# A change to a kernel

A Trainium2 kernel in raw Bass. Each change is traced through the code before it is run; then its result is given, and at the end why.

## The inputs

From the reference program:

~~~python
kernel_name = 'mk_conv_attn_hybrid_d4_conv_nchw1024_r2_6c6211'
~~~

The reference program's inputs, by name, type and shape:

~~~text
x: float32 [1, 512, 32, 32]
L0_conv_log_A: float32 [32]
L0_conv_dt_w: float32 [1, 32]
L0_conv_dt_b: float32 [1]
L0_conv_ln_w: float32 [32, 32]
L0_conv_ln_b: float32 [32, 32]
L1_conv_log_A: float32 [32]
L1_conv_w_dt: float32 [1, 32]
L1_conv_b_dt: float32 [1]
L2_attn_ln_w: float32 [2, 512]
L2_attn_ln_b: float32 [2, 512]
L2_attn_in_proj_w: float32 [2, 2144, 512]
L2_attn_conv_w: float32 [2, 1088, 4]
L2_attn_conv_b: float32 [2, 1088]
L2_attn_dt_bias: float32 [2, 32]
L2_attn_A_log: float32 [2, 32]
L2_attn_D: float32 [2, 32]
L2_attn_rms_w: float32 [2, 1024]
L2_attn_out_proj_w: float32 [2, 512, 1024]
L2_ffn_weight: float32 [512, 512]
L3_attn_norm_w: float32 [512]
L3_attn_in_proj_w: float32 [2308, 512]
L3_attn_in_proj_b: float32 [2308]
L3_attn_A_log: float32 [4]
L3_attn_D: float32 [4]
L3_attn_dt_bias: float32 [4]
L3_attn_out_proj_w: float32 [512, 1024]
L3_attn_out_proj_b: float32 [512]
L3_ffn_gate_w: float32 [8, 512]
L3_ffn_w1: float32 [8, 512, 2048]
L3_ffn_b1: float32 [8, 2048]
L3_ffn_w2: float32 [8, 2048, 512]
L3_ffn_b2: float32 [8, 512]
~~~

## The kernel

This version passes the check below. Parts that the changes do not touch are left out, as marked.

~~~python
from contextlib import ExitStack
import numpy as np
import concourse.bass as bass
from concourse import mybir
P = 128
F32 = mybir.dt.float32
F16 = mybir.dt.float16
U32 = mybir.dt.uint32
ACT = mybir.ActivationFunctionType
ALU = mybir.AluOpType
AX = mybir.AxisListType
ds = bass.ds
SEQ, SIDE = 512, 32
TOK = SIDE * SIDE
TT = TOK // P
D = 512
KD = D // P
GROUPS = 32
DI = 1024
JD = DI // P
NS = 32
H2 = 32
LAYERS = 2
TAPS = 4
# ... lines 25 to 30 stand in the diff
        self.nc, self.ctx, self.ins, self.out = nc, ctx, ins, out
        self.stage_end = self.sem("stage_end")
        self.stage_sems = None
        self.t = self.sb("t_res", [P, TT, D])
        self.stats = self.sb("t_stats", [P, TT, 6])
        self.ident = self.sb("ident", [P, P])
        self.tri = self.sb("tri", [P, P])
        self.after = self.sb("after", [P, P])
        self.after16 = self.sb("after16", [P, P], F16)
        self.tri16 = self.sb("tri16", [P, P], F16)
        self.ones = self.sb("ones", [P, P])
        self.sel16 = self.sb("sel16", [H2, JD, P], F16)
# ... lines 43 to 47 left out
    def sb(self, name, shape, dt=F32, ctx=None):
        return (ctx or self.ctx).enter_context(self.nc.sbuf_tensor(name, shape, dt))
    def sem(self, name, ctx=None):
        return (ctx or self.ctx).enter_context(self.nc.semaphore(name))
    def stage_sem(self, name, used):
        used.append(self.sem(name, self.stage_sems))
# ... lines 54 to 59 left out
    def zero_tables(self, e, zero):
        e.memset(zero[:], 0.0).then_inc(self.zero_set, 1)
        e.wait_ge(self.zero_set, 1)
        e.dma_start(self.xs_dram[0:FILLED * P, :].rearrange("(b p) f -> p b f", p=P),
                    zero[:].unsqueeze(1).to_broadcast([P, FILLED, D])).then_inc(self.zero_out, 16)
        e.dma_start(self.ys_dram[TOPK * TT * P:(FILLED - 2) * P, :].rearrange("(b p) f -> p b f", p=P),
                    zero[:].unsqueeze(1).to_broadcast([P, FILLED - 2 - TOPK * TT, D])).then_inc(self.zero_out, 16)
    def apart(self, e):
        e.sem_inc(self.passed, 1)
# ... lines 69 to 77 left out
def stage_l01(core, ps):
    nc, ins, t = core.nc, core.ins, core.t
    cx = ExitStack()
    sb = lambda n, s, d=F32: core.sb(n, s, d, cx)
# ... lines 82 to 108 left out
    dec_hi, dec_lo = sb("dec_hi01", [H2, D], F16), sb("dec_lo01", [H2, D], F16)
# ... lines 110 to 115 left out
    par_in = sem("par01_in")
    dve_own = sem("dve_own01")
    act_own = sem("act_own01")
# ... lines 119 to 145 left out
    def sp(e):
        for j in range(KD):
            e.dma_start(xcm[:, j, :], ins["x_cm"][j * P:(j + 1) * P, :]).then_inc(x_cm_in, 16)
        for dst, name in ((selT, "c_selT"), (g16, "c_g16"), (onesn, "c_onesn"), (lnw, "ln2d_w"), (lnb, "ln2d_b"),
                          (dtw, "dt_w01"), (dtb, "dt_b01"), (loga, "log_A01")):
            e.dma_start(dst[:], ins[name]).then_inc(par_in, 16)
        core.load_consts(e)
        e.dma_start(t[:], ins["x_tm"].rearrange("(i p) f -> p i f", p=P)).then_inc(x_tm_in, 16)
    def dve(e):
        own = Chain(e, dve_own)
# ... lines 156 to 176 left out
        own(e.scalar_tensor_tensor(out=sh[:], in0=mv[:, :, 0], scalar=-1.0, in1=rc[:], op0=ALU.mult, op1=ALU.mult))
        for j in range(KD):
            e.tensor_scalar(xcm[:, j, :], xcm[:, j, :], rc[:, j:j + 1], sh[:, j:j + 1], ALU.mult, ALU.add).then_inc(x_hat, 1)
        e.wait_ge(par_in, PAR)
# ... lines 181 to 188 left out
        for i in range(TT):
            e.tensor_tensor(grp(xn[:, i, :]), grp(t[:, i, :]), per_group(mg), ALU.subtract).then_inc(centred, 1)
# ... lines 191 to 202 left out
    def scans(e, l):
# ... lines 204 to 208 left out
        e.tensor_tensor(dec_lo[:], dec[:], dec_hi[:], ALU.subtract).then_inc(dec_low, 1)
# ... lines 210 to 226 left out
    def act(e):
        own = Chain(e, act_own)
# ... lines 229 to 231 left out
        e.wait_ge(par_in, PAR)
# ... lines 233 to 256 left out
    def pe(e):
        e.wait_ge(par_in, PAR)
# ... lines 259 to 296 left out
MB_DPROJ = 2 * DI + 2 * NS + H2
# ... lines 298 to 303 left out
def stage_mamba(core, ps):
    nc, ins, t = core.nc, core.ins, core.t
    cx = ExitStack()
    sb = lambda n, s, d=F32: core.sb("mb_" + n, s, d, cx)
# ... lines 308 to 315 left out
    raw = [ring[:, b * MB_DPROJ:(b + 1) * MB_DPROJ] for b in range(2)]
# ... lines 317 to 327 left out
    E = sb("E", [P, MB_ER * 512])
# ... lines 329 to 338 left out
    S = sb("S", [NS, DI])
# ... lines 340 to 345 left out
    dve_own, act_own, pool_own = sem("dve_own"), sem("act_own"), sem("pool_own")
    layer_open = sem("layer_open")
    ring_free = sem("ring_free")
    par_in = sem("par_in")
    raw_in = [sem(f"raw_in{b}") for b in range(2)]
    w_hi, w_lo = sem("w_hi"), sem("w_lo")
    var_done, sd_done = sem("var_done"), sem("sd_done")
    un_done, turned, uf_done, uhi_done, ulo_done = (sem(n) for n in ("un_done", "turned", "uf_done", "uhi_done", "ulo_done"))
# ... lines 354 to 382 left out
    def sp(e):
        e.dma_start(kept, t[:]).then_inc(t_kept, 16)
        with e.Fori(0, LAYERS) as l:
            e.wait_ge(ring_free, l + 1)
            for n in range(MB_PIECES):
                if n == 2:
                    e.wait_ge(layer_open, l + 1)
                    e.dma_start(par[:], ins["m_par"][l, :, :]).then_inc(par_in, 16)
                if n >= 2:
                    e.wait_ge(w_hi, l * MB_PIECES + n - 1)
                    e.wait_ge(w_lo, l * MB_PIECES + n - 1)
                if n < KD:
                    e.dma_start(raw[n % 2], W_IN[l, n * P:(n + 1) * P, :]).then_inc(raw_in[n % 2], 16)
# ... lines 396 to 401 left out
    def dve(e):
        own = Chain(e, dve_own)
        def aggregate():
# ... lines 405 to 407 left out
            e.tensor_scalar(rstd[:], mv[:, :, 1], MB_EPS, None, ALU.add).then_inc(var_done, 1)
        def lower(l, n):
            e.wait_ge(w_hi, l * MB_PIECES + (n + 1))
            if n < KD:
                e.tensor_tensor(wi_lo[:, n, :], raw[n % 2], wi_hi[:, n, :], ALU.subtract).then_inc(w_lo, 1)
            else:
                for q in range(4):
                    j = 4 * (n - KD) + q
                    x = e.scalar_tensor_tensor(out=wo_lo[:, j, :], in0=raw[n % 2][:, q * D:(q + 1) * D],
                                               scalar=par[:, MB_RMSW + j:MB_RMSW + j + 1], in1=wo_hi[:, j, :],
                                               op0=ALU.mult, op1=ALU.subtract)
                x.then_inc(w_lo, 1)
        def split_u(l, i):
# ... lines 421 to 426 left out
            e.tensor_tensor(u_lo[:, :, i * P:(i + 1) * P], v, hi, ALU.subtract).then_inc(ulo_done, 1)
# ... lines 428 to 432 left out
        e.wait_ge(sd_done, 1)
# ... lines 434 to 441 left out
        e.tensor_scalar(rstd[:], mv[:, :, 1], MB_EPS, None, ALU.add).then_inc(var_done, 1)
        e.wait_ge(var_done, 2)
        e.tensor_copy(rv[:], mv[:, 0, 0:1]).then_inc(layer_open, 1)
        start = own.n
        with e.Fori(0, LAYERS) as l:
# ... lines 447 to 449 left out
            e.wait_ge(sd_done, l + 2)
            own(e.reciprocal(rstd[:], rstd[:]))
            for i in range(TT):
                e.tensor_scalar(un[:, i, :], h[:, i, :], mv[:, i, 0:1], rstd[:, i:i + 1], ALU.subtract, ALU.mult)\
                    .then_inc(un_done, 1)
            lower(l, 0)
            lower(l, 1)
            e.wait_ge(par_in, (l + 1) * 16)
# ... lines 458 to 473 left out
            e.tensor_tensor(la[:], dt[:], nega[:].unsqueeze(1).to_broadcast([P, TT, H2]), ALU.mult).then_inc(la_done, 1)
            e.wait_ge(la_done, l + 1)
            own(e.tensor_copy(la_hi[:], la[:]))
            e.tensor_tensor(la_lo[:], la[:], la_hi[:], ALU.subtract).then_inc(split_la, 1)
# ... lines 478 to 515 left out
            def lower_y(g):
                e.wait_ge(yhi_done, g + 1)
                e.tensor_tensor(y_lo[:], y, y_hi[:], ALU.subtract).then_inc(ylo_done, 1)
# ... lines 519 to 599 left out
    def act(e):
        own = Chain(e, act_own)
        def upper(l, n):
            e.wait_ge(raw_in[n % 2], l * (MB_PIECES // 2 * 16) + (n // 2 + 1) * 16)
            if n < KD:
                e.activation(wi_hi[:, n, :], raw[n % 2], ACT.Copy).then_inc(w_hi, 1)
            else:
                for q in range(4):
                    j = 4 * (n - KD) + q
                    x = e.activation(wo_hi[:, j, :], raw[n % 2][:, q * D:(q + 1) * D], ACT.Copy,
                                     scale=par[:, MB_RMSW + j:MB_RMSW + j + 1])
                x.then_inc(w_hi, 1)
# ... lines 612 to 917 left out
def stage_ffn(core, ps):
    nc, ins, t = core.nc, core.ins, core.t
    cx = ExitStack()
    sb = lambda n, s, d=F32: core.sb("f_" + n, s, d, cx)
# ... lines 922 to 934 left out
    amax, tscale, inv, mult = (sb(n, [P, TT]) for n in ("amax", "tscale", "inv", "mult"))
# ... lines 936 to 940 left out
    dve_own = sem("dve_own")
    var_done, sd_done, magic_set = sem("var_done"), sem("sd_done"), sem("magic_set")
    tern_done, wsc_done = sem("tern_done"), sem("wsc_done")
    w_tr, w_ev, wsc_mm = sem("w_tr"), sem("w_ev"), sem("wsc_mm")
    un_done, turned, hi_done, lo_done = (sem(n) for n in ("un_done", "turned", "hi_done", "lo_done"))
    h_mm, qa_done, q_done, q_tr, q_ev, o_mm, o_done, t_done = (
        sem(n) for n in ("h_mm", "qa_done", "q_done", "q_tr", "q_ev", "o_mm", "o_done", "t_done"))
# ... lines 948 to 955 left out
    def dve(e):
        own = Chain(e, dve_own)
# ... lines 958 to 960 left out
        e.tensor_scalar(rstd[:], mv[:, :, 1], 1e-5, None, ALU.add).then_inc(var_done, 1)
# ... lines 962 to 966 left out
        e.wait_ge(sd_done, 1)
        own(e.reciprocal(rstd[:], rstd[:]))
        def weights(j):
            e.tensor_scalar(diag[:, j, :], core.ident[:], scale[:, j:j + 1], None, ALU.mult)
            own(e.tensor_scalar(low[:, j, :], wn[:, j, :], nhalf[:, j:j + 1], None, ALU.is_lt))
            e.scalar_tensor_tensor(out=tern[:, j, :], in0=wn[:, j, :], scalar=half[:, j:j + 1], in1=low[:, j, :],
                                   op0=ALU.is_gt, op1=ALU.subtract).then_inc(tern_done, 1)
        def normalise(i):
            if i >= 2:
                e.wait_ge(turned, i - 1)
            e.tensor_scalar(un[:, i % 2, :], t[:, i, :], mv[:, i, 0:1], rstd[:, i:i + 1], ALU.subtract, ALU.mult)\
                .then_inc(un_done, 1)
# ... lines 979 to 981 left out
        def low_part(i):
# ... lines 983 to 985 left out
            e.tensor_tensor(u_lo[:, i % 2, :], ps[:, i % 2, :], u_hi[:, i % 2, :], ALU.subtract).then_inc(lo_done, 1)
# ... lines 987 to 1000 left out
        def update(i):
# ... lines 1002 to 1004 left out
            if i >= 2:
                e.wait_ge(t_done, i - 1)
            e.scalar_tensor_tensor(out=upd[:, i % 2, :], in0=ps[:, 6 + i % 2, :], scalar=tscale[:, i:i + 1],
                                   in1=wscale[:], op0=ALU.mult, op1=ALU.mult).then_inc(o_done, 1)
        def statistics(i):
            e.wait_ge(t_done, i + 1)
            e.bn_stats(core.stats[:, i, :], t[:, i, :])
        rounds((0, normalise), (1, low_part), (2, quantise), (3, update), (4, statistics))
    def act(e):
        e.wait_ge(var_done, 1)
        e.activation(rstd[:], rstd[:], ACT.Sqrt).then_inc(sd_done, 1)
# ... lines 1016 to 1033 left out
    def pool(e):
        e.memset(minus_magic[:], -FF_MAGIC).then_inc(magic_set, 1)
        for i in range(TT):
            e.wait_ge(o_done, i + 1)
            e.tensor_tensor(t[:, i, :], t[:, i, :], upd[:, i % 2, :], ALU.add).then_inc(t_done, 1)
    def pe(e):
        def turn(i):
            e.wait_ge(un_done, i + 1)
# ... lines 1042 to 1088 left out
AT_DPROJ = 2 * DI + AT_HN + 2 * AT_HN * NS
AT_CX, AT_CDT, AT_CBC = DI, 2 * DI, 2 * DI + AT_HN
AT_PIECES = 6
AT_RAWS = 4
def stage_l3(core, ps):
    nc, ins, t = core.nc, core.ins, core.t
    cx = ExitStack()
    sb = lambda n, s, d=F32: core.sb("ab_" + n, s, d, cx)
# ... lines 1097 to 1101 left out
    raw = [sb(f"raw{b}", [P, AT_DPROJ]) for b in range(AT_RAWS)]
# ... lines 1103 to 1115 left out
    E, gm, M = sb("E", [P, AT_HN, P]), sb("gm", [P, AT_HN, P]), sb("M", [P, AT_HN, P])
    xs, xdt, xe, dx = (sb(n, [P, DI]) for n in ("xs", "xdt", "xe", "dx"))
    zt, th, sz, y1, y = (sb(n, [P, DI]) for n in ("zt", "th", "sz", "y1", "y"))
    S = sb("S", [NS, DI])
    yT_hi, yT_lo = sb("yT_hi", [P, DI], F16), sb("yT_lo", [P, DI], F16)
    dve_own, act_own = sem("dve_own"), sem("act_own")
    par_in, rstd_done = sem("par_in"), sem("rstd_done")
# ... lines 1123 to 1132 left out
     xe_done, dx_done, y2_done, y3_done, y_done, yt_mm, yhi_done, ylo_done, out_mm, t_done) = (s[n] for n in names)
# ... lines 1134 to 1145 left out
    def sp_ahead(e):
        e.dma_start(nw[:], ins["a_nw"]).then_inc(nw_in, 16)
        for n in range(KD):
            e.dma_start(raw[n][:], ins["a_in_w"][n * P:(n + 1) * P, :]).then_inc(raw_in[n], 16)
    def sp(e):
        for dst, name in zip((inb, outb, alog, dpar, dtb), PARS):
            e.dma_start(dst[:], ins[name].partition_broadcast(P)).then_inc(par_in, 16)
        for n in range(KD, AT_PIECES):
            e.wait_ge(w_hi, n - AT_RAWS + 1)
            e.wait_ge(w_lo, n - AT_RAWS + 1)
# ... lines 1156 to 1158 left out
        e.wait_ge(w_hi, AT_PIECES)
        e.wait_ge(w_lo, AT_PIECES)
    PAR = 16 * len(PARS)
    def dve(e):
        own = Chain(e, dve_own)
# ... lines 1164 to 1166 left out
        e.tensor_scalar(rstd[:], mv[:, :, 1], AT_LN_EPS, None, ALU.add).then_inc(var_done, 1)
        e.wait_ge(sd_done, 1)
# ... lines 1169 to 1171 left out
        e.tensor_scalar(r2[:], v2[:], AT_RMS_EPS, None, ALU.add).then_inc(var_done, 1)
        e.wait_ge(sd_done, 2)
# ... lines 1174 to 1182 left out
        e.wait_ge(par_in, PAR)
# ... lines 1184 to 1190 left out
        own(e.scalar_tensor_tensor(out=dt[:], in0=dtx[:], scalar=0.0, in1=dtl[:], op0=ALU.max, op1=ALU.add))
        e.wait_ge(nega_done, 1)
        e.tensor_tensor(la[:], dt[:], nega[:].unsqueeze(1).to_broadcast([P, TT, AT_HN]), ALU.mult).then_inc(la_done, 1)
# ... lines 1194 to 1225 left out
        def statistics(i, g):
            e.wait_ge(t_done, g + 1)
            core.apart(e)
            e.bn_stats(core.stats[:, i, :], t[:, i, :])
        def body(i, first, last):
            g = i
            e.wait_ge(g_mm, g + 1)
            e.tensor_tensor(gm[:], ps[:, 6, :].rearrange("p (h t) -> p h t", h=AT_HN),
                            core.tri[:].unsqueeze(1).to_broadcast([P, AT_HN, P]), ALU.mult).then_inc(gm_done, 1)
# ... lines 1235 to 1252 left out
            e.tensor_tensor(yT_lo[:], two(2, 4), yT_hi[:], ALU.subtract).then_inc(ylo_done, 1)
# ... lines 1254 to 1264 left out
            e.scalar_tensor_tensor(out=t[:, i, :], in0=ps[:, 0, :], scalar=0.5, in1=t[:, i, :], op0=ALU.mult,
                                   op1=ALU.add).then_inc(t_done, 1)
# ... lines 1267 to 1269 left out
    def upper(e, n):
        e.wait_ge(raw_in[n % AT_RAWS], (n // AT_RAWS + 1) * 16)
        if n < KD:
            e.activation(wi_hi[:, n, :], raw[n % AT_RAWS][:], ACT.Copy, scale=nw[:, n:n + 1]).then_inc(w_hi, 1)
        else:
            j = 4 * (n - KD)
            e.activation(wo_hi[:, j:j + 4, :], raw[n % AT_RAWS][:, 0:4 * D].rearrange("p (j f) -> p j f", j=4), ACT.Copy)\
                .then_inc(w_hi, 1)
    def lower(e, n):
        e.wait_ge(w_hi, n + 1)
        if n < KD:
            e.scalar_tensor_tensor(out=wi_lo[:, n, :], in0=raw[n % AT_RAWS][:], scalar=nw[:, n:n + 1], in1=wi_hi[:, n, :],
                                   op0=ALU.mult, op1=ALU.subtract).then_inc(w_lo, 1)
        else:
            j = 4 * (n - KD)
            e.tensor_tensor(wo_lo[:, j:j + 4, :], raw[n % AT_RAWS][:, 0:4 * D].rearrange("p (j f) -> p j f", j=4),
                            wo_hi[:, j:j + 4, :], ALU.subtract).then_inc(w_lo, 1)
    def low_part(e, i):
        e.wait_ge(hi_done, i + 1)
        e.tensor_tensor(u_lo[:, :, i * P:(i + 1) * P], ps[:, i % 4, :].rearrange("p (k c) -> p k c", k=KD),
                        u_hi[:, :, i * P:(i + 1) * P], ALU.subtract).then_inc(lo_done, 1)
    def act(e):
        own = Chain(e, act_own)
        e.wait_ge(nw_in, 16)
        e.wait_ge(var_done, 1)
        e.activation(rstd[:], rstd[:], ACT.Sqrt).then_inc(sd_done, 1)
        e.wait_ge(var_done, 2)
        e.activation(r2[:], r2[:], ACT.Sqrt).then_inc(sd_done, 1)
        upper(e, 0)
        e.wait_ge(rstd_done, 1)
        def normalise(i):
            if i >= 2:
                e.wait_ge(turned, i - 1)
            e.activation(un[:, i % 2, :], t[:, i, :], ACT.Identity, bias=shift[:, i:i + 1], scale=rstd[:, i:i + 1])\
                .then_inc(un_done, 1)
# ... lines 1305 to 1315 left out
        e.wait_ge(par_in, PAR)
# ... lines 1317 to 1342 left out
    def pool(e):
        e.memset(S[:], 0.0).then_inc(zeroed, 1)
        e.wait_ge(zeroed, 1)
        e.wait_ge(un_done, TT)
        e.wait_ge(par_in, PAR)
        e.tensor_tensor(t[:], t[:], outb[:].unsqueeze(1).to_broadcast([P, TT, D]), ALU.add).then_inc(bias_added, 1)
# ... lines 1349 to 1363 left out
    def pe(e):
        for i in range(TT):
            e.wait_ge(un_done, i + 1)
# ... lines 1367 to 1371 left out
        e.wait_ge(w_lo, KD)
# ... lines 1373 to 1379 left out
        def project(i, out, col, width):
            for k in range(KD):
                for m, (a, b) in enumerate(((u_hi, wi_hi), (u_hi, wi_lo), (u_lo, wi_hi))):
                    x = e.matmul(out, a[:, k, ds(i * P, P)], b[:, k, col:col + width],
# ... lines 1384 to 1403 left out
        def body(i, first, last):
            g = i
            e.wait_ge(bc_done, g + 1)
            if first:
# ... lines 1408 to 1438 left out
            if not last:
# ... lines 1440 to 1447 left out
            if not last:
                project_z(i + 1, 1)
            e.wait_ge(ylo_done, g + 1)
            if not first:
                e.wait_ge(t_done, g)
# ... lines 1453 to 1457 left out
            if not last:
# ... lines 1459 to 1461 left out
EX_F = 2048
EX_FB = EX_F // P
EX_GB = 4
EX_FG = EX_FB // EX_GB
EX_PIECES = 8
EX_MAGIC = 1.5 * 2.0 ** 23
EX_LN_EPS = 1e-5
# ... lines 1469 to 1491 stand in the diff
    topi, topf = sb("topi", [P, TT, E], U32), sb("topf", [P, TT, E])
# ... lines 1493 to 1534 stand in the diff
        body(E - 2, 0, False)
        body(E - 1, 1, True)
    def load(e, m, q):
        e.dma_start(raw[q], ins["e_w"][ds(m * P, P), :]).then_inc(raw_in[q], 16)
    def sp_ahead(e):
        for m in range(2):
            load(e, m, m)
    def sp(e):
        for dst, name in PARS:
            e.dma_start(dst[:], ins[name]).then_inc(par_in, 16)
        for m in range(2, EX_PIECES):
            e.wait_ge(wlo_done, m - 1)
            load(e, m, m % 2)
        for q in range(EX_RAWS):
            if q < 2:
                e.wait_ge(wlo_done, EX_PIECES - 1 + q)
            if q == 0:
                e.wait_ge(scattered, 16 * TT * TOPK)
                e.wait_ge(xg_in, 16)
            load(e, EX_PIECES + q, q)
        with e.Fori(EX_PIECES // EX_RAWS + 1, E * EX_PIECES // EX_RAWS) as i:
            for q in range(EX_RAWS):
                e.wait_ge(wlo_done, i * EX_RAWS + (q - EX_RAWS + 1))
                load(e, i * EX_RAWS + q, q)
        for i in range(TT):
            e.wait_ge(t_done, TOPK * (i + 1))
            e.dma_start(core.out[i * P:(i + 1) * P, :], t[:, i, :]).then_inc(out_sent, 16)
        e.wait_ge(out_sent, 16 * TT)
    def dve(e):
        own = Chain(e, dve_own)
        e.sem_inc(hlo_done, HLO0)
        e.sem_inc(y_ev, YEV0)
# ... lines 1567 to 1569 left out
        e.tensor_scalar(rstd[:], mv[:, :, 1], EX_LN_EPS, None, ALU.add).then_inc(var_done, 1)
        e.wait_ge(sd_done, 1)
        own(e.reciprocal(rstd[:], rstd[:]))
        for i in range(TT):
            e.tensor_scalar(un[:, i, :], t[:, i, :], mv[:, i, 0:1], rstd[:, i:i + 1], ALU.subtract, ALU.mult)\
                .then_inc(un_done, 1)
        for n in range(len(EX_FIRST_AT)):
            lower(e, 0, 0, n, n % 2)
        wide = lambda x: x.unsqueeze(2).to_broadcast([P, TT, E])
        e.wait_ge(logits, 1)
        own(e.tensor_copy(lg[:], ps[:, 7, 0:TT * E].rearrange("p (i x) -> p i x", i=TT)))
        own(e.tensor_reduce(red[:], lg[:], AX.X, ALU.max))
        e.tensor_tensor(lg[:], lg[:], wide(red[:]), ALU.subtract).then_inc(max_done, 1)
        e.wait_ge(exp_done, 1)
        own(e.tensor_reduce(inv[:], pr[:], AX.X, ALU.add))
        own(e.reciprocal(inv[:], inv[:]))
        own(e.tensor_tensor(pr[:], pr[:], wide(inv[:]), ALU.mult))
        for i in range(TT):
            x = e.max(top[:, i, :], pr[:, i, :])
        own(x)
        for i in range(TT):
            x = e.max_index(topi[:, i, :], top[:, i, :], pr[:, i, :])
        own(x)
# ... lines 1593 to 1599 stand in the diff
        e.wait_ge(ranks, 1)
        own(e.tensor_copy(tot[:], ps[:, 6, 0:TT * E].rearrange("p (i x) -> p i x", i=TT)))
        for i in range(TT):
            own(e.tensor_tensor(before[:, i + 1, :], before[:, i, :], tot[:, i, :], ALU.add))
        own(e.tensor_scalar(nb[:], before[:, TT, :], 1.0 / P, 0.5 - 0.5 / P, ALU.mult, ALU.add))
        own(e.tensor_scalar(nb[:], nb[:], EX_MAGIC, None, ALU.add))
# ... lines 1606 to 1614 stand in the diff
        own(e.tensor_tensor(pos[:], pos[:], first_slot[:].unsqueeze(1).to_broadcast([P, TT, E]), ALU.add))
        for k in range(TOPK):
            own(e.tensor_tensor(pk[:], pick[k][:], pos[:], ALU.mult))
# ... lines 1618 to 1623 stand in the diff
        def add_bias(tiles):
            for i in tiles:
                e.wait_ge(b2_mm, i + 1)
                e.tensor_tensor(t[:, i, :], t[:, i, :], ps[:, i % 4, :], ALU.add).then_inc(b2_done, 1)
        for n in range(len(EX_FIRST_AT), EX_MIX_AT):
            lower(e, 0, 0, n, n % 2)
        add_bias(range(TT // 2))
        lower(e, 0, 0, EX_PIECES - 2, 0)
        add_bias(range(TT // 2, TT - 1))
        lower(e, 0, 0, EX_PIECES - 1, 1)
        add_bias((TT - 1,))
        e.wait_ge(b2_done, TT)
        e.sem_inc(h_taken, H_TAKEN0)
        lower_x(e, 0)
        def bias(x, s, j):
            e.wait_ge(h_mm, s * EX_FG + (j + 1))
            e.wait_ge(hlo_done, s * EX_FG + (j + 1))
            e.tensor_tensor(hb[:, j % 2, :].rearrange("p (c n) -> p c n", c=EX_GB),
                            ps[:, j, :].rearrange("p (c n) -> p c n", c=EX_GB),
                            b1[:, ds(x, 1), j * EX_GB:(j + 1) * EX_GB].rearrange("p o c -> p (o c)").unsqueeze(2)
                            .to_broadcast([P, EX_GB, P]), ALU.add).then_inc(h_taken, 1)
# ... lines 1645 to 1662 stand in the diff
            if k:
                e.wait_ge(t_done, n)
            e.scalar_tensor_tensor(out=t[:, i, :], in0=un[:, n % TT, :], scalar=top[:, i, k:k + 1], in1=t[:, i, :],
# ... lines 1666 to 1676 stand in the diff
            .then_inc(xlo_done, 1)
    def upper_x(e, s):
        e.wait_ge(turned, s + 1)
        e.copy(x_hi[:], ps[:, 4, :].rearrange("p (k n) -> p k n", k=KD)).then_inc(xhi_done, 1)
    def act(e):
# ... lines 1682 to 1688 stand in the diff
            e.wait_ge(turned0, i + 1)
            e.copy(hb[:, i % 2, :], ps[:, i % 2, :]).then_inc(copied0, 1)
            if i in EX_FIRST_AT:
                first_upper(EX_FIRST_AT.index(i))
        e.wait_ge(max_done, 1)
        e.activation(pr[:], lg[:], ACT.Exp).then_inc(exp_done, 1)
        for n in range(len(EX_FIRST_AT), EX_PIECES):
            if n == EX_MIX_AT:
                e.wait_ge(mix_turned, 1)
# ... lines 1698 to 1705 stand in the diff
                    e.wait_ge(y_mm, s + YMM0)
                e.activation(hb[:, j % 2, :], hb[:, j % 2, :], ACT.Silu).then_inc(silu_done, 1)
# ... lines 1708 to 1714 stand in the diff
                e.wait_ge(un_done, i + 1)
                if i >= 2:
                    e.wait_ge(copied0, i - 1)
                for k in range(KD):
                    x = e.transpose(ps[:, i % 2, k * P:(k + 1) * P], un[:, i, k * P:(k + 1) * P], core.ident[:])
                x.then_inc(turned0, 1)
            if i == 1:
                e.wait_ge(par_in, PAR)
            if i >= 1:
                e.wait_ge(copied0, i)
# ... lines 1725 to 1727 left out
        x.then_inc(logits, 1)
        e.wait_ge(mask_done, 1)
        m2 = mask[:].rearrange("p i x -> p (i x)")
        e.matmul(ps[:, 7, TT * E:2 * TT * E], core.tri[:], m2, start=True, stop=True)
        e.matmul(ps[:, 6, 0:TT * E], core.ones[:], m2, start=True, stop=True).then_inc(ranks, 1)
        e.wait_ge(mix_done, 1)
        for i in range(TT):
            x = e.transpose(ps[0:E, 6 + i // 4, (i % 4) * P:(i % 4 + 1) * P], mask[:, i, :], core.ident[:])
        x.then_inc(mix_turned, 1)
        e.wait_ge(mix_ev, 1)
        for i in range(TT):
            if i >= 4:
                e.wait_ge(b2_done, i - 3)
# ... lines 1741 to 1747 stand in the diff
            for k in range(KD):
# ... lines 1749 to 1756 stand in the diff
                e.wait_ge(h_taken, s * EX_FG + (j + 1))
                for c in range(EX_GB):
# ... lines 1759 to 1765 stand in the diff
            e.wait_ge(wlo_done, x * EX_PIECES + EX_PIECES)
            for j in range(EX_FG):
                e.wait_ge(hlo_done, s * EX_FG + (j + 1 + HLO0))
                if j == 0:
# ... lines 1770 to 1779 stand in the diff
        for i in range(TT):
            for k in range(TOPK):
                e.indirect_dma_start(out=xs_dram, out_offset=bass.IndirectOffsetOnAxis(ap=slot[:, k, i:i + 1], axis=0),
                                     in_=un[:, i, :], in_offset=None).then_inc(scattered, 16)
        e.wait_ge(scattered, 16 * TT * TOPK)
        def fetch(s):
            e.dma_start(xg[:], xs_dram[ds(s * P, P), :]).then_inc(xg_in, 16)
        fetch(0)
# ... lines 1788 to 1794 stand in the diff
            e.wait_ge(y_ev, s + 1 + YEV0)
            core.apart(e)
# ... lines 1797 to 1804 stand in the diff
        core.apart(e)
        for n in range(TOPK * TT):
            i, k = n // TOPK, n % TOPK
            if n >= TT:
                e.wait_ge(t_done, n - TT + 1)
            e.indirect_dma_start(out=un[:, n % TT, :], out_offset=None, in_=ys_dram[0:(FILLED - 2) * P, :],
# ... lines 1811 to 1813 left out
def program(nc, ins, out):
    with ExitStack() as ctx:
        core = Core(nc, ctx, ins, out)
        ps = ctx.enter_context(nc.psum_tensor("banks", [P, 8, 512], F32))
        stages = []
        before = ctx.enter_context(ExitStack())
        for make in (stage_l01, stage_mamba, stage_ffn, stage_l3, stage_moe):
# ... lines 1821 to 1825 left out
            stages.append(stage)
# ... lines 1827 to 1831 left out
        block = ctx.enter_context(nc.Block())
        @block.sync
        def _(sp):
            for k, stage in enumerate(stages):
# ... lines 1836 to 1839 left out
                sp.sem_inc(core.stage_end, 1)
        @block.scalar
        def _(act):
            for k, stage in enumerate(stages):
                open_stage(act, k)
                stage["act"](act)
                act.drain().then_inc(core.stage_end, 1)
        @block.vector
        def _(dve):
            for k, stage in enumerate(stages):
                open_stage(dve, k)
                stage["dve"](dve)
                dve.drain().then_inc(core.stage_end, 1)
        @block.gpsimd
        def _(pool):
            for k, stage in enumerate(stages):
# ... lines 1856 to 1861 left out
                pool.drain().then_inc(core.stage_end, 1)
        @block.tensor
        def _(pe):
            for k, stage in enumerate(stages):
                open_stage(pe, k)
                stage["pe"](pe)
                pe.drain().then_inc(core.stage_end, 1)
def shape_constants():
    k = np.arange(P)
    c = {"c_ident": np.eye(P, dtype=np.float32),
         "c_tri": (k[:, None] <= k[None, :]).astype(np.float32),
         "c_after": (k[:, None] > k[None, :]).astype(np.float32)}
    c["c_tri16"] = c["c_tri"].astype(np.float16)
    c["c_after16"] = c["c_after"].astype(np.float16)
    c["c_ones"] = np.ones((P, P), np.float32)
    r, j, p = np.arange(H2)[:, None, None], np.arange(JD)[None, :, None], k[None, None, :]
    c["c_sel16"] = (r == 4 * j + p // 32).astype(np.float16)
    c["c_selT"] = (np.arange(H2)[None, None, :] == 4 * j + k[:, None, None] // 32).astype(np.float32)
    per_group = SEQ // GROUPS
    c["c_g16"] = ((k[:, None] // per_group == k[None, :] // per_group) / per_group).astype(np.float32)
    c["c_onesn"] = np.full((P, P), 1 / (per_group * TOK), np.float32)
    signs = np.ones((1, 1))
# ... lines 1884 to 1890 stand in the diff
    columns = lambda a: a.reshape(LAYERS, -1, P).transpose(0, 2, 1)
    par = np.zeros((LAYERS, P, MB_NPAR), np.float32)
    conv_w, conv_b = i["L2_attn_conv_w"], i["L2_attn_conv_b"]
    par[:, :, MB_LNW:MB_LNW + KD] = columns(i["L2_attn_ln_w"])
    par[:, :, MB_LNB:MB_LNB + KD] = columns(i["L2_attn_ln_b"])
    par[:, :, MB_CVW:MB_CVB] = conv_w[:, :DI].reshape(LAYERS, JD, P, TAPS).transpose(0, 2, 1, 3).reshape(LAYERS, P, -1)
# ... lines 1897 to 1899 left out
    par[:, :, MB_DCOL:MB_RMSW] = columns(np.repeat(i["L2_attn_D"], DI // H2, axis=1))
# ... lines 1901 to 1903 left out
    w1 = i["L3_ffn_w1"].reshape(E, KD, P, EX_F)
    w2 = i["L3_ffn_w2"].reshape(E, EX_FG, EX_GB, P, D).transpose(0, 1, 3, 2, 4).reshape(E, EX_FG, P, EX_F)
    return {
        "x_cm": x, "x_tm": x.T,
        "ln2d_w": i["L0_conv_ln_w"].reshape(TT, P).T, "ln2d_b": i["L0_conv_ln_b"].reshape(TT, P).T,
        "dt_w01": np.stack([np.tile(i["L0_conv_dt_w"][0], 4), np.tile(i["L1_conv_w_dt"][0], 4)], 1),
        "dt_b01": np.stack([np.tile(i["L0_conv_dt_b"], SIDE), np.tile(i["L1_conv_b_dt"], SIDE)], 1),
        "log_A01": np.stack([i["L0_conv_log_A"], i["L1_conv_log_A"]], 1),
# ... lines 1912 to 1919 left out
        "e_w": np.concatenate([w1, w2], 1).reshape(-1, EX_F)}
def kernel(**inputs):
    import concourse.bacc as bacc
    from concourse.bass_utils import run_bass_kernel_spmd
    arrays = {**shape_constants(), **laid_out({k: np.asarray(v) for k, v in inputs.items()})}
    arrays = {k: np.ascontiguousarray(v) for k, v in arrays.items()}
    nc = bacc.Bacc("TRN2", target_bir_lowering=False, num_devices=1)
    ins = {k: nc.dram_tensor(k, v.shape, mybir.dt.from_np(v.dtype), kind="ExternalInput").ap() for k, v in arrays.items()}
# ... lines 1928 to 1930 left out
    return np.ascontiguousarray(np.asarray(result).T).reshape(1, SEQ, SIDE, SIDE)
~~~

## The check

Each version is built for the chip and then run in the instruction-level simulator with its race detector on. The run must end, and the outputs must be finite and agree with the reference within bounds. A version can fail by a data race, a semaphore race, a deadlock, NaN or inf, wrong values, a read of memory that it has not written, or a refusal by the build. The simulator fills memory that was never written with NaN and refuses most reads of bytes that still belong to an earlier tile.

## Change 1, to the kernel above

~~~diff
--- before.py
+++ after.py
@@ -25,6 +25,8 @@
 E, TOPK = 8, 2
 BLOCKS = TOK // P
 FILLED = TOPK * TT + E + 1
+MOST = FILLED - 2
+LEAST = TOPK * TT
 TABLE = FILLED + BLOCKS
 class Core:
     def __init__(self, nc, ctx, ins, out):
@@ -1469,23 +1471,24 @@
 EX_FIRST_AT = (1, 2, 5, 6)
 EX_MIX_AT = 6
 EX_RAWS = 4
+PLAN_OWNER = 2 * E + 1
+PLAN_SIDE = PLAN_OWNER + MOST
 def stage_moe(core, ps):
     nc, ins, t = core.nc, core.ins, core.t
     cx = ExitStack()
     sb = lambda n, s, d=F32: core.sb("eb_" + n, s, d, cx)
     used = []
     sem = lambda n: core.stage_sem("e_" + n, used)
-    w_hi, w_lo = [sb("w_hi0", [P, EX_PIECES, EX_F], F16)], [sb("w_lo0", [P, EX_PIECES, EX_F], F16)]
+    w_hi, w_lo = sb("w_hi", [P, 2, EX_PIECES, EX_F], F16), sb("w_lo", [P, 2, EX_PIECES, EX_F], F16)
     raw = [sb(f"raw{b}", [P, EX_F])[:] for b in range(2)]
     un = sb("un", [P, TT, D])
     room = un[:].rearrange("p i f -> p (i f)")
     raw += [room[:, b * EX_F:(b + 1) * EX_F] for b in range(2)]
-    w_hi.append(sb("w_hi1", [P, EX_PIECES, EX_F], F16))
-    w_lo.append(sb("w_lo1", [P, EX_PIECES, EX_F], F16))
     gw = sb("gw", [P, KD, E])
     b1, b2 = sb("b1", [P, E, EX_FB]), sb("b2", [E, D])
-    iota = sb("iota", [P, E])
+    iota = sb("iota", [P, 2 * E + MOST])
     mv, rstd = sb("mv", [P, TT, 2]), sb("rstd", [P, TT])
+    reached, owner = sb("reached", [P, MOST, E]), sb("owner", [P, 2, MOST])
     lg, pr, top, pos, pk = (sb(n, [P, TT, E]) for n in ("lg", "pr", "top", "pos", "pk"))
     pick = [sb(f"pick{k}", [P, TT, E]) for k in range(TOPK)]
     mask, tot = sb("mask", [P, TT, E]), sb("tot", [P, TT, E])
@@ -1493,42 +1496,46 @@
     red, inv = sb("red", [P, TT]), sb("inv", [P, TT])
     before = sb("before", [P, TT + 1, E])
     nb, cum, first, first_slot = (sb(n, [P, E]) for n in ("nb", "cum", "first", "first_slot"))
-    plan = sb("plan", [P, 2 * E + 1], U32)
+    plan = sb("plan", [P, PLAN_SIDE + MOST], U32)
     slotf, slot = sb("slotf", [P, TOPK, TT]), sb("slot", [P, TOPK, TT], U32)
     xg, x_hi, x_lo = sb("xg", [P, D]), sb("x_hi", [P, KD, P], F16), sb("x_lo", [P, KD, P], F16)
     hb = sb("hb", [P, 2, EX_GB * P])
     h_hi, h_lo = sb("h_hi", [P, EX_FG, EX_GB * P], F16), sb("h_lo", [P, EX_FG, EX_GB * P], F16)
     y = sb("y", [P, D])
     xs_dram, ys_dram = core.xs_dram, core.ys_dram
-    names = """par_in var_done sd_done un_done turned0 copied0 logits max_done exp_done mask_done ranks table_done
+    names = """par_in var_done sd_done un_done turned0 copied0 logits max_done exp_done mask_done ranks table_done plan_done
          scattered xg_in turned xhi_done xlo_done whi_done wlo_done h_mm h_taken silu_done hhi_done
-        hlo_done y_mm y_ev y_out expert_done t_done y_sent out_sent mix_done mix_turned mix_ev b2_mm b2_done dve_own act_own""".split()
+        hlo_done y_mm y_ev y_out t_done y_sent out_sent mix_done mix_turned mix_ev b2_mm b2_done dve_own act_own""".split()
     s_ = {n: sem(n) for n in names}
-    (par_in, var_done, sd_done, un_done, turned0, copied0, logits, max_done, exp_done, mask_done, ranks, table_done,
+    (par_in, var_done, sd_done, un_done, turned0, copied0, logits, max_done, exp_done, mask_done, ranks, table_done, plan_done,
      scattered, xg_in, turned, xhi_done, xlo_done, whi_done, wlo_done, h_mm, h_taken, silu_done,
-     hhi_done, hlo_done, y_mm, y_ev, y_out, expert_done, t_done, y_sent, out_sent, mix_done, mix_turned, mix_ev, b2_mm, b2_done, dve_own, act_own) = \
+     hhi_done, hlo_done, y_mm, y_ev, y_out, t_done, y_sent, out_sent, mix_done, mix_turned, mix_ev, b2_mm, b2_done, dve_own, act_own) = \
         (s_[n] for n in names)
     raw_in = [core.sem(f"e_raw_in{b}") for b in range(EX_RAWS)]
     back = [sem(f"back{b}") for b in range(TT)]
     PARS = ((gw, "e_gw"), (b1, "e_b1"), (b2, "e_b2"), (iota, "c_iota"))
     PAR = 16 * len(PARS)
-    H_TAKEN0, HLO0, YMM0, YEV0, YSENT0, EXPERT0 = EX_FG, 2, 1, 1, 1, 1
-    def experts(e, piece, block, end):
+    H_TAKEN0, HLO0, YMM0, YEV0, YSENT0 = EX_FG, 2, 1, 1, 1
+    def blocks(e, block):
+        total = e.value_load(plan[0:1, 2 * E:2 * E + 1], min_val=LEAST, max_val=MOST)
+        with e.Fori(0, LEAST) as s:
+            block(s)
+        with e.Fori(LEAST, MOST) as s:
+            with e.If(s < total):
+                block(s)
+    def experts(e, pieces, block):
         def body(x, side, last):
             count = e.value_load(plan[0:1, ds(x, 1)], min_val=0, max_val=BLOCKS)
-            start = e.value_load(plan[0:1, ds(x + E, 1)], min_val=0, max_val=FILLED - 2)
+            start = e.value_load(plan[0:1, ds(x + E, 1)], min_val=0, max_val=MOST)
             with e.Fori(0, EX_PIECES // EX_RAWS) as i:
-                for q in range(2):
-                    if piece and not last:
-                        for n in (2 * q, 2 * q + 1):
-                            piece(x + 1, 1 - side, i * EX_RAWS + n, n, x * (EX_PIECES // EX_RAWS) + i)
-                    with e.If(i * 2 + q < count):
-                        block(x, side, start + (i * 2 + q))
-            with e.Fori(EX_PIECES // 2, BLOCKS) as b:
+                with e.If(i < count):
+                    block(x, start + i, lambda: None if last else pieces(x + 1, 1 - side, i, start))
+                with e.Else():
+                    if not last:
+                        pieces(x + 1, 1 - side, i, start)
+            with e.Fori(EX_PIECES // EX_RAWS, BLOCKS) as b:
                 with e.If(b < count):
-                    block(x, side, start + b)
-            if end:
-                end(x)
+                    block(x, start + b, lambda: None)
         with e.Fori(0, E // 2 - 1) as i:
             body(i * 2, 0, False)
             body(i * 2 + 1, 1, False)
@@ -1593,7 +1600,7 @@
         own(e.tensor_copy(topf[:], topi[:]))
         e.wait_ge(par_in, PAR)
         for k in range(TOPK):
-            x = e.tensor_tensor(pick[k][:], iota[:].unsqueeze(1).to_broadcast([P, TT, E]), wide(topf[:, :, k]), ALU.is_equal)
+            x = e.tensor_tensor(pick[k][:], iota[:, 0:E].unsqueeze(1).to_broadcast([P, TT, E]), wide(topf[:, :, k]), ALU.is_equal)
         own(x)
         e.tensor_tensor(mask[:], pick[0][:], pick[1][:], ALU.add).then_inc(mask_done, 1)
         own(e.memset(before[:, 0, :], 0.0))
@@ -1606,9 +1613,6 @@
         own(e.tensor_scalar(nb[:], nb[:], EX_MAGIC, None, ALU.subtract))
         own(e.tensor_tensor_scan(cum[:], core.ones[:, 0:E], nb[:], 0.0, ALU.mult, ALU.add))
         own(e.tensor_tensor(first[:], cum[:], nb[:], ALU.subtract))
-        e.tensor_copy(plan[:, 0:E], nb[:])
-        e.tensor_copy(plan[:, E:2 * E], first[:])
-        own(e.tensor_copy(plan[:, 2 * E:], cum[:, E - 1:E]))
         own(e.tensor_scalar(first_slot[:], first[:], float(P), None, ALU.mult))
         own(e.tensor_tensor(pos[:], ps[:, 7, TT * E:2 * TT * E].rearrange("p (i x) -> p i x", i=TT), mask[:], ALU.subtract))
         own(e.tensor_tensor(pos[:], pos[:], before[:, 0:TT, :], ALU.add))
@@ -1618,6 +1622,16 @@
             own(e.tensor_reduce(slotf[:, k, :], pk[:], AX.X, ALU.add))
         e.tensor_copy(slot[:], slotf[:]).then_inc(table_done, 1)
         e.wait_ge(table_done, 1)
+        e.tensor_copy(plan[:, 0:E], nb[:])
+        e.tensor_copy(plan[:, E:2 * E], first[:])
+        e.tensor_copy(plan[:, 2 * E:2 * E + 1], cum[:, E - 1:E])
+        own(e.tensor_tensor(reached[:], cum[:].unsqueeze(1).to_broadcast([P, MOST, E]),
+                            iota[:, 2 * E:].unsqueeze(2).to_broadcast([P, MOST, E]), ALU.is_le))
+        own(e.tensor_reduce(owner[:, 0, :], reached[:], AX.X, ALU.add))
+        own(e.tensor_tensor(reached[:], reached[:], iota[:, E:2 * E].unsqueeze(1).to_broadcast([P, MOST, E]), ALU.mult))
+        own(e.tensor_reduce(owner[:, 1, :], reached[:], AX.X, ALU.add))
+        e.tensor_scalar(plan[:, PLAN_OWNER:PLAN_SIDE], owner[:, 0, :], float(E - 1), None, ALU.min)
+        e.tensor_copy(plan[:, PLAN_SIDE:], owner[:, 1, :]).then_inc(plan_done, 1)
         e.tensor_tensor(pick[0][:], pick[0][:], wide(top[:, :, 0]), ALU.mult)
         own(e.tensor_tensor(pick[1][:], pick[1][:], wide(top[:, :, 1]), ALU.mult))
         e.tensor_tensor(mask[:], pick[0][:], pick[1][:], ALU.add).then_inc(mix_done, 1)
@@ -1645,18 +1659,23 @@
         def low(s, j):
             e.wait_ge(hhi_done, s * EX_FG + (j + 1))
             e.tensor_tensor(h_lo[:, j, :], hb[:, j % 2, :], h_hi[:, j, :], ALU.subtract).then_inc(hlo_done, 1)
-        def block(x, side, s):
+        def block(x, s, pieces):
             for j in range(EX_FG):
                 bias(x, s, j)
                 if j:
                     low(s, j - 1)
             low(s, EX_FG - 1)
             lower_x(e, s + 1)
+            pieces()
             e.wait_ge(y_mm, s + 1 + YMM0)
             e.wait_ge(y_sent, s + YSENT0)
             core.apart(e)
             e.tensor_copy(y[:], ps[:, 5, :]).then_inc(y_ev, 1)
-        experts(e, lambda x, side, n, q, m: lower(e, x, side, n, q), block, None)
+        def pieces(x, side, i, start):
+            for q in range(EX_RAWS):
+                lower(e, x, side, i * EX_RAWS + q, q)
+        e.wait_ge(plan_done, 1)
+        experts(e, pieces, block)
         for n in range(TOPK * TT):
             i, k = n // TOPK, n % TOPK
             e.wait_ge(back[n % TT], 16 * (n // TT + 1))
@@ -1666,11 +1685,10 @@
                                    op0=ALU.mult, op1=ALU.add).then_inc(t_done, 1)
     def lower(e, x, side, n, q):
         e.wait_ge(whi_done, x * EX_PIECES + (n + 1))
-        e.tensor_tensor(w_lo[side][:, n, :], raw[q], w_hi[side][:, n, :], ALU.subtract).then_inc(wlo_done, 1)
-    def upper(e, x, side, n, q, m):
+        e.tensor_tensor(w_lo[:, side, n, :], raw[q], w_hi[:, side, n, :], ALU.subtract).then_inc(wlo_done, 1)
+    def upper(e, side, n, q, m):
         e.wait_ge(raw_in[q], (m + 1 + (EX_PIECES // 2 if q < 2 else 0)) * 16)
-        e.wait_ge(expert_done, x)
-        e.copy(w_hi[side][:, n, :], raw[q]).then_inc(whi_done, 1)
+        e.copy(w_hi[:, side, n, :], raw[q]).then_inc(whi_done, 1)
     def lower_x(e, s):
         e.wait_ge(xhi_done, s + 1)
         e.tensor_tensor(x_lo[:], ps[:, 4, :].rearrange("p (k n) -> p k n", k=KD), x_hi[:], ALU.subtract)\
@@ -1682,7 +1700,7 @@
         own = Chain(e, act_own)
         def first_upper(n):
             e.wait_ge(raw_in[n % 2], 16 * (n // 2 + 1))
-            e.copy(w_hi[0][:, n, :], raw[n % 2]).then_inc(whi_done, 1)
+            e.copy(w_hi[:, 0, n, :], raw[n % 2]).then_inc(whi_done, 1)
         e.wait_ge(var_done, 1)
         e.activation(rstd[:], rstd[:], ACT.Sqrt).then_inc(sd_done, 1)
         for i in range(TT):
@@ -1698,8 +1716,8 @@
                 e.copy(hb[0:E, :, :], ps[0:E, 6:8, :]).then_inc(mix_ev, 1)
             first_upper(n)
         upper_x(e, 0)
-        e.wait_ge(table_done, 1)
-        def block(x, side, s):
+        e.wait_ge(plan_done, 1)
+        def block(x, s, pieces):
             for j in range(EX_FG):
                 e.wait_ge(h_taken, s * EX_FG + (j + 1 + H_TAKEN0))
                 if j == 0:
@@ -1708,7 +1726,12 @@
                 e.wait_ge(silu_done, s * EX_FG + (j + 1))
                 e.copy(h_hi[:, j, :], hb[:, j % 2, :]).then_inc(hhi_done, 1)
             upper_x(e, s + 1)
-        experts(e, lambda x, side, n, q, m: upper(e, x, side, n, q, m), block, None)
+            pieces()
+        def pieces(x, side, i, start):
+            e.wait_ge(y_mm, start + YMM0)
+            for q in range(EX_RAWS):
+                upper(e, side, i * EX_RAWS + q, q, (x - 1) * (EX_PIECES // EX_RAWS) + i)
+        experts(e, pieces, block)
     def pe(e):
         for i in range(TT + 1):
             if i < TT:
@@ -1741,7 +1764,6 @@
             e.matmul(ps[:, i % 4, :], hb[0:E, i // 4, (i % 4) * P:(i % 4 + 1) * P], b2[:], start=True, stop=True)\
                 .then_inc(b2_mm, 1)
         e.sem_inc(y_mm, YMM0)
-        e.sem_inc(expert_done, EXPERT0)
         def turn(s):
             e.wait_ge(xg_in, s * 16 + 16)
             core.apart(e)
@@ -1749,8 +1771,10 @@
                 x = e.transpose(ps[:, 4, k * P:(k + 1) * P], xg[:, k * P:(k + 1) * P], core.ident[:])
             x.then_inc(turned, 1)
         turn(0)
-        e.wait_ge(table_done, 1)
-        def block(x, side, s):
+        e.wait_ge(plan_done, 1)
+        def block(s):
+            x = e.value_load(plan[0:1, ds(s + PLAN_OWNER, 1)], min_val=0, max_val=E - 1)
+            side = e.value_load(plan[0:1, ds(s + PLAN_SIDE, 1)], min_val=0, max_val=1)
             e.wait_ge(wlo_done, x * EX_PIECES + KD)
             e.wait_ge(xlo_done, s + 1)
             for j in range(EX_FG):
@@ -1759,7 +1783,8 @@
                     f = j * EX_GB + c
                     for k in range(KD):
                         for m, (a, b) in enumerate(((w_hi, x_hi), (w_hi, x_lo), (w_lo, x_hi))):
-                            o = e.matmul(ps[:, j, c * P:(c + 1) * P], a[side][:, k, f * P:(f + 1) * P], b[:, k, :],
+                            o = e.matmul(ps[:, j, c * P:(c + 1) * P],
+                                         a[:, ds(side, 1), k, f * P:(f + 1) * P].rearrange("p o c -> p (o c)"), b[:, k, :],
                                          start=(k == 0 and m == 0), stop=(k == KD - 1 and m == 2))
                 o.then_inc(h_mm, 1)
             turn(s + 1)
@@ -1770,10 +1795,11 @@
                     e.wait_ge(y_ev, s + YEV0)
                 for c in range(EX_GB):
                     for m, (a, b) in enumerate(((h_hi, w_hi), (h_hi, w_lo), (h_lo, w_hi))):
-                        o = e.matmul(ps[:, 5, :], a[:, j, c * P:(c + 1) * P], b[side][:, KD + j, c * D:(c + 1) * D],
+                        o = e.matmul(ps[:, 5, :], a[:, j, c * P:(c + 1) * P],
+                                     b[:, ds(side, 1), KD + j, c * D:(c + 1) * D].rearrange("p o c -> p (o c)"),
                                      start=(j == 0 and c == 0 and m == 0), stop=(j == EX_FG - 1 and c == EX_GB - 1 and m == 2))
             o.then_inc(y_mm, 1)
-        experts(e, None, block, lambda x: e.drain().then_inc(expert_done, 1))
+        blocks(e, block)
     def pool(e):
         e.wait_ge(un_done, TT)
         e.wait_ge(table_done, 1)
@@ -1788,7 +1814,7 @@
         e.wait_ge(turned, 1)
         fetch(1)
         e.sem_inc(y_sent, YSENT0)
-        def block(x, side, s):
+        def block(s):
             e.wait_ge(turned, s + 2)
             core.apart(e)
             fetch(s + 2)
@@ -1797,8 +1823,9 @@
             e.dma_start(ys_dram[ds(s * P, P), :], y[:]).then_inc(y_out, 16)
             e.wait_ge(y_out, s * 16 + 16)
             e.sem_inc(y_sent, 1)
-        experts(e, None, block, None)
-        total = e.value_load(plan[0:1, 2 * E:2 * E + 1], min_val=TOPK * TT, max_val=FILLED - 2)
+        e.wait_ge(plan_done, 1)
+        blocks(e, block)
+        total = e.value_load(plan[0:1, 2 * E:2 * E + 1], min_val=LEAST, max_val=MOST)
         e.wait_ge(y_out, total * 16)
         e.wait_ge(xg_in, total * 16 + 32)
         e.wait_ge(wlo_done, E * EX_PIECES)
@@ -1884,7 +1911,7 @@
     while signs.shape[0] < D:
         signs = np.block([[signs, signs], [signs, -signs]])
     c["c_had"] = signs.astype(np.float16)
-    c["c_iota"] = np.tile(np.arange(E, dtype=np.float32), (P, 1))
+    c["c_iota"] = np.tile(np.concatenate([np.arange(E), 1 - 2 * (np.arange(E) % 2), np.arange(MOST)]).astype(np.float32), (P, 1))
     return c
 def laid_out(i):
     x = i["x"].reshape(SEQ, TOK)
~~~

### Trace

1. The hunks in order.
- Constants: `MOST` = 25 - 2 = 23, `LEAST` = 16, `PLAN_OWNER` = 17, `PLAN_SIDE` = 40.
- Buffers: `w_hi` and `w_lo` become single `[P, 2, 8, 2048]` F16 tensors, allocated before `raw`. Formerly one half of each stood before `raw` and `un`, the other after. `iota` grows to 39 columns, `plan` to 63; `reached` and `owner` are new.
- Semaphores: `plan_done` in, `expert_done` and `EXPERT0` out.
- Control: `blocks` drives PE and Pool by slot; `experts` drives DVE and ACT, with `pieces` inside or in `Else`.
- DVE: the `plan` writes move after `table_done`, plus an owner and side table.
- ACT: `upper` drops `expert_done`; `pieces` waits `y_mm`.
- PE: operands use `ds(side, 1)`; the drain per expert goes.
- Pool: waits `plan_done`, uses `blocks`. `c_iota` gets 39 columns.

2. The plan table. `reached` is `cum <= s`, with `s` from `iota[:, 2 * E:]` = 0..22. Its row sum counts the experts that end at or before `s`, which is the owner, and an empty expert is counted too. Past the total the sum is 8, clamped to 7. The signs 1, -1, 1, ... sum to owner mod 2, since `cum` rises and `reached` is a prefix. The widths 17..39 and 40..62 fit 63. The chain `own(...)` separates each dependent pair, and the last write carries `plan_done`. ACT, PE, DVE and Pool each wait for it before a `value_load`. The values come out right.

3. The trip counts. 2048 assignments make at least 16 blocks, and rounding over 8 experts adds at most 7, giving 23. `Fori(0, 16)` plus the guarded `Fori(16, 23)` visits 0..22, matching DVE and ACT, whose `start + i` with `count` at most 8 runs the same slots in order. PE's loads stay inside `plan`: s = 22 reads columns 39 and 62.

4. Is a weight half overwritten while PE reads it? ACT's `pieces(x + 1, 1 - side, i, start)` runs `e.wait_ge(y_mm, start + YMM0)`. For expert 0 that is 1, met by PE's initial `sem_inc`. For start = 5 it is 6: blocks 0..4 are complete, so every expert before x is finished. The Trainium skill's TensorE page says matmuls complete in program order, so the last matmul's increment covers the earlier ones. DVE's `w_lo` write follows `whi_done`, hence the same wait. With an empty expert, the old `w_hi` read by DVE is ordered through `wlo_done`, the SP load and `raw_in`. This place holds.

5. Can the new order cycle? In block s ACT reaches `pieces` after `upper_x(e, s + 1)`, which needs `turn(s + 1)` from PE, already past block start - 1. DVE's `pieces` waits for `whi_done` from ACT at the same position. PE's wait `wlo_done, x * EX_PIECES + EX_PIECES` concerns pieces lowered during body x - 1. SP's loads: i = 3, q = 0 waits `wlo_done` 9, that is piece 8 lowered; the last, i = 15, q = 3, waits 60, piece 59. In the `Else` with count 0, `y_mm` at start + 1 needs only earlier blocks, whose DVE and ACT parts were issued before. No cycle appears.

6. `raw_in` counts: the argument `(x - 1) * 2 + i` with the next expert equals the old `x * 2 + i`. For expert 1, i = 0, q = 0 the wait is (0 + 1 + 4) * 16 = 80, the fifth load of `raw[0]`. Agrees.

7. Space, in bytes per partition: `w_hi` and `w_lo` 131072, `raw` 16384, `un` 16384, `t` 16384, `h_hi`/`h_lo` 8192, `hb` 4096, `xg`, `x_hi`/`x_lo` and `y` 6144, core constants about 4800, `b1`/`b2` 2560, the small tables about 4976. That is near 211000, against about 208 KiB usable (224 KiB less 16 KiB of descriptor scratch on the skill's SBUF page). About 2 KB remain. The left-out core lines 43 to 47 likely hold unseen attributes such as `passed`, `zero_set`, `zero_out`, `xs_dram` and `ys_dram`, so it seems to fit.

8. What does moving `raw` do? `sp_ahead` runs `load(e, m, m)` for m = 0, 1 with no wait at all. It writes `raw[0]` and `raw[1]`. The name, the `raw_in` semaphores taken from `core.sem` rather than from the stage's set, and the end of the preceding stage's `sp` show when it runs. That `sp` closes with `e.wait_ge(w_hi, AT_PIECES)` and `e.wait_ge(w_lo, AT_PIECES)`, which only say that stage_l3's own `raw` buffers have been consumed. SP then goes on to load for stage_moe while stage_l3 computes. The program lines 1836 to 1839 that call it are left out.

9. Which bytes are those? Each stage allocates from the same base once the former one is released. Before the change `raw` lay at base + 65536 .. 81920 (after `w_hi0` and `w_lo0`, 32768 each). In stage_l3, AT_HN = 4 (`ps[:, 6, :]` holds AT_HN heads of 128), so AT_DPROJ = 2308 and one `raw` takes 9232 bytes, four 36928. If `wi_hi`/`wi_lo` (36928) and `wo_hi`/`wo_lo` (16384) precede them, they span 53312 .. 90240, which encloses the old place. That explains the odd former split of the weights around `raw`.

10. After the change `raw` lies at base + 131072 .. 147456. Stage_l3's `raw` cannot plausibly lie there. Its operands, `raw`, `u_hi`/`u_lo` (16384), `un` (4096) and the broadcast `inb` and `outb` (about 11280) come to some 122000, then, after smaller tiles not counted here, `E, gm, M` (6144), then `xs, xdt, xe, dx` from above 128000, then `zt` and its fellows. The loads land on scan working tiles that DVE, ACT, Pool and PE write and read until the last tile. Lines 1097 to 1115 are partly left out, so the exact tile is uncertain; but the printed tail from `E` on is 51200 bytes, all of it live late.

11. Does anything order them? `load` increments only `raw_in`, and SP has waited only for `w_hi` and `w_lo`, reached before the scan's last tiles. The other engines' `stage_end` increments come later and are not waited on by an ahead load. DMA writes of 8192 bytes per partition therefore run against stage_l3's accesses with nothing between.

12. Weighing. Plan, loops, semaphores and weight reuse close. The open fault is the prefetch into relocated `raw`: it occurs during stage_l3, before any changed code of stage_moe runs, and would be reported as unordered accesses to SBUF; corrupted values would be its second face. The remaining doubt is the unseen call of `sp_ahead` and the unseen tiles. The forecast is a data race.

Verdict before the run: it fails with a data race (chance of passing: 17 in 100).

### Result

The version failed with a data race.

~~~text
RaceCondition: Single-core race (core 0)
WRITE(ab_xs) without proper synchronization with prior op WRITE(eb_raw0) that updates e_raw_in0 to 16, but this WRITE only waited on e_raw_in0 >= 0 since its last clear or decrement (2 increments before that are not counted). The prior op is SDMA packets on HWDGE queue of SP (qSPDynamicHW) engines 0,1,2,3,4,5,6,7,8,9,10,11,12,13,14,15 (#50 on engine 0).
Prior Instruction I-166 :  SP DMACopy wait:S[a_w_lo]>=6 out=[dt.float32@eb_raw0_set:[[2048, 128], [1, 2048]]] in=[dt.float32@e_w_set:[[2048, 128], [1, 2048]]] queue=qSPDynamicHW mode=Copy oob_is_err=True cce_op=AluOpType.bypass single_packet=False ant_dge_precooked=True  update:S[e_raw_in0]+=16
Current Instruction I-2939 : DVE TensorTensor wait:S[a_x_mm]>=1 out=[dt.float32@ab_xs_set:[[1024, 128], [1, 1024]]] in=[dt.float32@banks_set+1024:[[4096, 128], [1, 1024]], dt.float32@ab_inb_set+1024:[[2308, 128], [1, 1024]]] op=AluOpType.add  update:S[a_x_done]++1
~~~

## Trying a fix

Steps 8 to 11 found this fault. The message's prior op, I-166, is the `sp_ahead` load into `eb_raw0`, after `a_w_lo` >= 6. DVE's I-2939 then writes `ab_xs`, waiting only for `a_x_mm`; its wait on `e_raw_in0` is 0. `raw` must return 65536 bytes into the stage.

~~~diff
--- before.py
+++ after.py
@@ -1480,9 +1480,10 @@
     used = []
     sem = lambda n: core.stage_sem("e_" + n, used)
-    w_hi, w_lo = sb("w_hi", [P, 2, EX_PIECES, EX_F], F16), sb("w_lo", [P, 2, EX_PIECES, EX_F], F16)
+    w_hi = sb("w_hi", [P, 2, EX_PIECES, EX_F], F16)
     raw = [sb(f"raw{b}", [P, EX_F])[:] for b in range(2)]
     un = sb("un", [P, TT, D])
     room = un[:].rearrange("p i f -> p (i f)")
     raw += [room[:, b * EX_F:(b + 1) * EX_F] for b in range(2)]
+    w_lo = sb("w_lo", [P, 2, EX_PIECES, EX_F], F16)
     gw = sb("gw", [P, KD, E])
     b1, b2 = sb("b1", [P, E, EX_FB]), sb("b2", [E, D])
~~~

`w_hi` with both halves takes 2 * 8 * 2048 * 2 = 65536 bytes, exactly what `w_hi0` and `w_lo0` took, so `raw` and `un` regain the offsets of the passing kernel. `w_lo` follows with the space of the former second halves, and the total stays the same. Both operands keep their `ds(side, 1)` indexing. The risk is a second fault in the part of the expert stage that the first run may not have reached; its counts and waits close on paper, so a pass is likely. Chance of passing: 84 in 100.

The patched version passed the check.

The run confirms that, with `raw` and `un` back at their former offsets, no race is reported and the expert stage ends with right values. It was not run on a chip. The patch takes the early loads off `ab_xs` and adds no wait. It gives up only the adjacency of `w_hi` and `w_lo`; the `ds(side, 1)` operands and the block tables stay. Safety still rests on placement, and this check reports no other fault.

## Why change 1 failed

The rule is the message's: a write to bytes that a DMA also writes must be ordered against that DMA. To come after it, the write needs a wait that proves the DMA complete, such as one on its semaphore, on its own engine or through a chain of waits; to come before it, the DMA's issue must wait for the write. Here neither holds, and a wait in DVE alone would still let `xs` overwrite the loaded weights. Before the change placement protected these lines. At 65536 `raw` likely lay on stage_l3's own `raw`, which the waits on `w_hi` and `w_lo` free; those lines are partly left out. A chip could be harmed (not run): the load spoils `xs`, or a write of `xs` spoils the loaded weights.

The trace in hindsight. The forecast was right. Steps 8 to 11 decided it: `load(e, m, m)` with no wait of its own, the move from 65536 to 131072, and stage_l3's scan tiles there. Step 10's layout, about 122000 plus 6144 for `E, gm, M`, with the smaller tiles before them counted too, puts `xs` at about 137000 to 141200, which meets `raw[0]` at 131072 to 139264.

Those steps rested on left-out lines for the call of `sp_ahead`, the shared base and the tile order; step 7 guessed at the core's lines. The message settles that the load was not ordered before stage_l3's write. The patched version, with the same tensor sizes, settles the space doubt of step 7 and, for this check, the doubts of steps 2 to 6.

To carry over. When a change reorders, merges or resizes SBUF allocations in a stage whose first loads are issued before the earlier stage ends, recompute the byte range of each early-loaded tile. Check that the issuing queue's waits, direct or through a chain, cover the last use of every tile of the earlier stage in that range.
